# A change to a kernel

A Trainium2 kernel in raw Bass. Each change is traced through the code before it is run; then its result is given, and at the end why.

## The inputs

From the reference program:

~~~python
kernel_name = 'mk_adaln_d1_jaxref_r2_e56152'
_drawn_inputs = setup_inputs
def setup_inputs(seed: int=0):
    np.random.seed(seed)
    _w = jnp.asarray
    def _L0_attn_setup():
        import jax, jax.numpy as jnp
        import numpy as np
        EPS = 1e-12
        key = jax.random.key(seed)
        k1, k2 = jax.random.split(key)
        b, n, d = (4, 2048, 512)
        x = jax.random.normal(k1, (b, n, d), dtype=jnp.float32)
        W_qkva = jax.random.normal(k2, (3 * d, d), dtype=jnp.float32) * 0.02
        gamma = jnp.ones((d,), dtype=jnp.float32)
        return {'x': x, 'W_qkva': W_qkva, 'gamma': gamma}
    _L0_attn_in = _L0_attn_setup()
    def _L0_ffn_setup():
        import jax, jax.numpy as jnp
        import numpy as np
        BLOCK = 16
        _GRID = jnp.array([0.0, 0.5, 1.0, 1.5, 2.0, 3.0, 4.0, 6.0], dtype=jnp.float32)
        _MID = jnp.array([0.25, 0.75, 1.25, 1.75, 2.5, 3.5, 5.0], dtype=jnp.float32)
        def fp4_quant_dequant(x):
            shape = x.shape
            xb = x.reshape(shape[:-1] + (shape[-1] // BLOCK, BLOCK))
            scale = jnp.max(jnp.abs(xb), axis=-1, keepdims=True) / 6.0
            scale = jnp.maximum(scale, jnp.float32(1e-12))
            xn = xb / scale
            idx = jnp.searchsorted(_MID, jnp.abs(xn))
            q = _GRID[idx] * jnp.sign(xn) * scale
            return q.reshape(shape)
        def fp4_linear(x, w):
            xq = fp4_quant_dequant(x)
            wq = fp4_quant_dequant(w)
            return jnp.einsum('bsk,nk->bsn', xq, wq)
        key = jax.random.key(seed)
        k1, k2, k3, k4 = jax.random.split(key, 4)
        H, I = (512, 1408)
        x = jax.random.normal(k1, (4, 2048, H), dtype=jnp.float32)
        w_gate = jax.random.normal(k2, (I, H), dtype=jnp.float32) * 0.02
        w_up = jax.random.normal(k3, (I, H), dtype=jnp.float32) * 0.02
        w_down = jax.random.normal(k4, (H, I), dtype=jnp.float32) * 0.02
        return {'x': x, 'w_gate': w_gate, 'w_up': w_up, 'w_down': w_down}
    _L0_ffn_in = _L0_ffn_setup()
    _L0_c = _w((lambda *s: np.random.randn(*s).astype(np.float32) * 0.05)(2, 512))
    _L0_wmod = _w((lambda *s: np.random.randn(*s).astype(np.float32) * 0.05)(512, 6 * 512) * 512 ** (-0.5))
    _d = {'L0_attn_x': _L0_attn_in['x'], 'L0_attn_W_qkva': _L0_attn_in['W_qkva'], 'L0_attn_gamma': _L0_attn_in['gamma'], 'L0_ffn_w_gate': _L0_ffn_in['w_gate'], 'L0_ffn_w_up': _L0_ffn_in['w_up'], 'L0_ffn_w_down': _L0_ffn_in['w_down'], 'L0_c': _L0_c, 'L0_wmod': _L0_wmod}
    _x0 = _d['L0_attn_x']
    _d['L0_attn_x'] = jax.random.normal(jax.random.fold_in(jax.random.key(seed), 1), (2, 4096, 512), dtype=_x0.dtype)
    del _x0
    return _d
def setup_inputs(seed=0):
    import zlib
    import numpy as np
    out = dict(_drawn_inputs(seed))
    spreads = {'L0_attn_gamma': (1.0, 0.6)}
    factors = {'L0_ffn_w_gate': 2.689}
    for name, (base, spread) in spreads.items():
        noise = np.random.default_rng([zlib.crc32(name.encode()), seed]).standard_normal(out[name].shape)
        drawn = base * np.exp(spread * noise) if base else spread * noise
        out[name] = jnp.asarray(drawn.astype(out[name].dtype))
    for name, factor in factors.items():
        out[name] = (out[name] * factor).astype(out[name].dtype)
    return out
~~~

## The kernel

This version passes the check below. Parts that the changes do not touch are left out, as marked.

~~~python
from contextlib import ExitStack
import concourse.bass as bass
from concourse import mybir
ALU = mybir.AluOpType
ACT = mybir.ActivationFunctionType
AX = mybir.AxisListType
F32 = mybir.dt.float32
F16 = mybir.dt.float16
I32 = mybir.dt.int32
P = 128
LN_EPS = 1e-5
NORM_EPS = 1e-12
SCALE_EPS = 1e-12
BLOCK = 16
EXPONENT = 0x7F800000
HALF_BIT = 0x00400000
U_BITS = 10
X_BITS = 14
H_BITS = 12
MAGIC = 1.5 * 2.0 ** 22
Z_FACTOR = 2.0 ** 22 - 1.0
def adaln_block_kernel(nc, x, w_qkva, gamma, w_gate, w_up, w_down, c, w_mod, out):
    B, S, D = x.shape
    F = w_gate.shape[0]
    KD = D // P
    KF = F // P
    GT = 512
    NJ = GT // P
    NG = S // GT
    NT = S // P
    CH = D // P
    NQ = 3 * CH
    CHUNKS = [(s, min(GT, F - s)) for s in range(0, F, GT)]
    NC = len(CHUNKS)
    NBX, NBF = D // BLOCK, F // BLOCK
    ARENA = 24576
    assert D == GT and F % P == 0 and NC == 3 and NG % 2 == 0 and NT % 2 == 0
    x1_dram = nc.dram_tensor("x1_scratch", (B, S, D), F32, kind="Internal").ap()
# ... lines 39 to 42 left out
    with ExitStack() as ctx:
        def sb(name, shape, dt=F32):
            return ctx.enter_context(nc.sbuf_tensor(name, shape, dt))
        def sem(name):
            return ctx.enter_context(nc.semaphore(name))
        wq_hi, wq_lo = (sb(f"wq_{h}", [P, KD, 3 * D], F16) for h in ("hi", "lo"))
        wgu_flat = [sb(f"wgu_{h}", [P, KD * 2 * F], F16) for h in ("hi", "lo")]
        wd_flat = [sb(f"wd_{h}", [P, KF * D], F16) for h in ("hi", "lo")]
        wgu_hi, wgu_lo = (t[:, :].rearrange("p (k n) -> p k n", k=KD) for t in wgu_flat)
        wd_hi, wd_lo = (t[:, :].rearrange("p (k n) -> p k n", k=KF) for t in wd_flat)
# ... lines 53 to 57 left out
        NV = (B + 1) * KD
# ... lines 59 to 69 left out
        arena = sb("arena", [P, ARENA])
        used = [0]
        def view(n):
            used[0] += n
            assert used[0] <= ARENA, used[0]
            return arena[:, used[0] - n:used[0]]
        bank = [ctx.enter_context(nc.psum_tensor(f"bank{n}", [P, 512], F32)) for n in range(8)]
        LEAD = 3
        def wait(eng, s, value):
            if not (isinstance(value, int) and value <= 0):
                eng.wait_ge(s, value)
        def groups(eng, body):
            for b in range(B):
                for g in range(LEAD):
                    body(b * NG + g, g % 2, b, g == 0, False, "gate, up")
                middle = "down" if b == B - 1 else "gate, up"
                with eng.Fori(b * NG + LEAD, b * NG + NG - 3, 2) as i:
                    body(i, 1, b, False, False, middle)
                    body(i + 1, 0, b, False, False, middle)
                for g in range(NG - 3, NG):
                    body(b * NG + g, g % 2, b, False, g == NG - 1,
                         None if b == B - 1 and g == NG - 1 else middle)
        def tiles(eng, body):
            for b in range(B):
# ... lines 94 to 100 left out
                body(b * NT + NT - 2, 0, b, False, False, after, after)
                body(b * NT + NT - 1, 1, b, False, True, after, after)
        wmod = view(KD * 6 * D).rearrange("p (n k m) -> p n k m", n=6, k=KD)
        wq_nat = view(NQ * D).rearrange("p (n k) -> p n k", n=NQ)
# ... lines 105 to 107 left out
        u = [None, None]
        uT_hi = [view(KD * GT // 2).bitcast(F16).rearrange("p (k t) -> p k t", k=KD) for _ in range(2)]
        uT_lo = [view(KD * GT // 2).bitcast(F16).rearrange("p (k t) -> p k t", k=KD) for _ in range(2)]
        xr = view(NJ * D).rearrange("p (j d) -> p j d", j=NJ)
        w_raw, w_exp = view(F), view(F)
# ... lines 113 to 122 left out
        raw_gate, raw_up = (t[:, :].bitcast(F32) for t in wgu_flat)
        raw_down = [t[:, :].bitcast(F32) for t in wd_flat]
        bn = sb("bn", [P, 2, NJ, 6])
        mv = sb("mv", [P, 2, NJ, 2])
        rstd = sb("rstd", [P, 2, NJ])
        shift = sb("shift", [P, 2, NJ])
        ssq = sb("ssq", [P, 2, NJ])
        rnorm = sb("rnorm", [P, 2, NJ])
        c_loaded, wq_loaded = sem("c_loaded"), sem("wq_loaded")
        wmod_loaded = [sem(f"wmod_loaded{n}") for n in range(6)]
        ident_zero, ident_ready = sem("ident_zero"), sem("ident_ready")
        silu_ready, c_wide_ready = sem("silu_ready"), sem("c_wide_ready")
        mod_ready, mod_copied = sem("mod_ready"), sem("mod_copied")
        vec_turned = sem("vec_turned")
        ga_turned, setup_step = sem("ga_turned"), sem("setup_step")
        max_ready, max_all = sem("max_ready"), sem("max_all")
        gamma_scaled = sem("gamma_scaled")
        wq_turned, wq_hi_ready, wq_split = sem("wq_turned"), sem("wq_hi_ready"), sem("wq_split")
        raw_loaded = [sem(f"raw_loaded{w}") for w in range(3)]
        wmax_ready, wmax_all, wk_ready = sem("wmax_ready"), sem("wmax_all"), sem("wk_ready")
        xs_loaded = [sem(f"xs_loaded{p}") for p in range(2)]
        xr_loaded, x1_stored = sem("xr_loaded"), sem("x1_stored")
        bn_ready, mv_ready = sem("bn_ready"), sem("mv_ready")
        var_ready, rstd_ready, mr_ready, shift_ready = sem("var_ready"), sem("rstd_ready"), sem("mr_ready"), sem("shift_ready")
        xhat_ready, ca_ready, h_ready = sem("xhat_ready"), sem("ca_ready"), sem("h_ready")
        ssq_ready, ssq_kept, pow_ready, rnorm_ready = sem("ssq_ready"), sem("ssq_kept"), sem("pow_ready"), sem("rnorm_ready")
        u_ready, uT_turned, uT_hi_ready, uT_ready = sem("u_ready"), sem("uT_turned"), sem("uT_hi_ready"), sem("uT_ready")
        a_ready, kv_ready, q_ready = sem("a_ready"), sem("kv_ready"), sem("q_ready")
        decay_ready, state_ready, mix_ready = sem("decay_ready"), sem("state_ready"), sem("mix_ready")
        mix_turned, x1_ready = sem("mix_turned"), sem("x1_ready")
        w_loaded = sem("w_loaded")
        w_amax_ready, w_s_ready, w_r_ready, w_z_ready = sem("w_amax_ready"), sem("w_s_ready"), sem("w_r_ready"), sem("w_z_ready")
        w_exp_ready, w_y_ready, w_t_ready, w_n_ready = sem("w_exp_ready"), sem("w_y_ready"), sem("w_t_ready"), sem("w_n_ready")
        w_sn_ready, w_dq_ready = sem("w_sn_ready"), sem("w_dq_ready")
        w_turned, w_hi_ready, w_lo_ready = sem("w_turned"), sem("w_hi_ready"), sem("w_lo_ready")
        NGA = B * NG
        q_bank, kv_bank, a_bank, t_bank = bank[0:2], bank[2:4], bank[4:6], bank[6:8]
        ROWS = ((1, one_ca, 1.0), (0, sa, 0.0), (4, one_cb, 1.0), (3, sbb, 0.0), (5, gb, 0.0))
        MOD = [(b, *row) for row in ROWS for b in range(B)]
        NMOD, NMIX = len(MOD), 2 * B
        assert KF == (B - 1) * NG + LEAD and CH == NG - LEAD - 1
        DOWN = [(k0, min(4, KF - k0)) for k0 in range(0, KF, 4)]
        def w_banks(kind):
            if kind == "gate, up":
                return [(D, lambda half, i, w=w: half[0][:, :, bass.ds(i * P + w * F, P)]) for w in range(2)]
            return [(nk * P, lambda half, i, k0=k0, nk=nk: half[1][:, k0:k0 + nk, bass.ds((i - KF) * P, P)])
                    for k0, nk in DOWN]
        def banks_before(i, kind):
            return 2 * i if kind == "gate, up" else (2 * KF - len(DOWN) * KF) + len(DOWN) * i
        def w_width(kind):
            return 2 * D if kind == "gate, up" else F
        with nc.Block() as block:
            @block.sync
            def _(sp):
                sp.dma_start(vec_rows[0:B * KD, :], c.rearrange("b (k p) -> (b k) p", p=P)).then_inc(c_loaded, 16)
                sp.dma_start(vec_rows[B * KD:NV, :], gamma.rearrange("(k p) -> k p", p=P)).then_inc(c_loaded, 16)
                sp.dma_start(wq_nat, w_qkva.rearrange("(n p) k -> p n k", p=P)).then_inc(wq_loaded, 16)
                w_mod_part = w_mod.rearrange("(k p) (n m) -> n p k m", p=P, n=6)
                for part in (1, 0):
                    sp.dma_start(wmod[:, part], w_mod_part[part]).then_inc(wmod_loaded[part], 16)
                sp.dma_start(xs[0], x_group[0]).then_inc(xs_loaded[0], 16)
                for part in (2, 4, 3, 5):
                    sp.dma_start(wmod[:, part], w_mod_part[part]).then_inc(wmod_loaded[part], 16)
                sp.dma_start(xs[1], x_group[1]).then_inc(xs_loaded[1], 16)
                for w, (raw, src) in enumerate(((raw_gate, w_gate), (raw_up, w_up))):
                    sp.dma_start(raw.rearrange("p (n k) -> p n k", k=D),
                                 src.rearrange("(n p) k -> p n k", p=P)).then_inc(raw_loaded[w], 16)
                w_down_tile = w_down.rearrange("(n p) k -> p n k", p=P)
                for half, raw in enumerate(raw_down):
                    sp.dma_start(raw.rearrange("p (n k) -> p n k", k=F),
                                 w_down_tile[:, half * CH // 2:(half + 1) * CH // 2, :]).then_inc(raw_loaded[2], 16)
                w_gate_tile = w_gate.rearrange("(n p) k -> n p k", p=P)
                w_up_tile = w_up.rearrange("(n p) k -> n p k", p=P)
                w_down_tile = w_down.rearrange("(n p) k -> n p k", p=P)
                sp.wait_ge(mod_ready, NMOD)
                sp.wait_ge(ga_turned, 1)
                def group(i, p, b, first, last, kind):
                    if kind:
                        wait(sp, w_turned, banks_before(i, kind))
                        if kind == "gate, up":
                            sp.dma_start(w_raw[:, 0:D], w_gate_tile[i]).then_inc(w_loaded, 16)
                            sp.dma_start(w_raw[:, D:2 * D], w_up_tile[i]).then_inc(w_loaded, 16)
                        else:
                            sp.dma_start(w_raw[:, 0:D], w_down_tile[i - KF][:, 0:D]).then_inc(w_loaded, 16)
                            sp.dma_start(w_raw[:, D:F], w_down_tile[i - KF][:, D:F]).then_inc(w_loaded, 16)
                    if not (isinstance(i, int) and i + 2 >= NGA):
                        sp.wait_ge(ssq_ready, NJ * (i + 1))
                        sp.dma_start(xs[p], x_group[i + 2]).then_inc(xs_loaded[p], 16)
                    if not (b == 0 and first):
                        sp.wait_ge(x1_ready, NJ * i)
                        sp.dma_start(x1_group[i - 1], xr).then_inc(x1_stored, 16)
                        sp.wait_ge(x1_stored, 16 * i)
                    sp.dma_start(xr, x_group[i]).then_inc(xr_loaded, 16)
                groups(sp, group)
                sp.wait_ge(x1_ready, NJ * NGA)
                sp.dma_start(x1_group[NGA - 1], xr).then_inc(x1_stored, 16)
                sp.wait_ge(x1_stored, 16 * NGA)
            @block.gpsimd
            def _(pool):
                pool.memset(ident[:, :], 0.0).then_inc(ident_zero, 1)
                for t, value in ((minus_half, -0.5), (minus_one, -1.0), (ln_eps, LN_EPS),
                                 (h_minus, -(2.0 ** (H_BITS - 1))), (spare, 1.0)):
                    pool.memset(t[:, :], value).then_inc(ident_zero, 1)
                pool.wait_ge(ident_zero, 6)
                pool.affine_select(out=ident[:, :], in_=ident[:, :], compare_op=ALU.not_equal, fill=1.0,
                                   base=0, pattern=[[-1, P]], channel_multiplier=1).then_inc(ident_ready, 1)
                pool.wait_ge(max_ready, 2)
                pool.partition_all_reduce(col("q_max", 2), col("q_part", 2), P,
                                          bass.bass_isa.ReduceOp.max).then_inc(max_all, 1)
                def adaln(i, p, b, after_shift=None):
                    pool.wait_ge(mv_ready, NJ * (i + 1))
                    pool.tensor_tensor(rstd[:, p, :], mv[:, p, :, 1], ln_eps[:, 0:NJ], ALU.add).then_inc(var_ready, 1)
                    pool.wait_ge(var_ready, i + 1)
                    pool.tensor_tensor(rstd[:, p, :], rstd[:, p, :], minus_half[:, 0:NJ], ALU.pow).then_inc(rstd_ready, 1)
                    pool.wait_ge(rstd_ready, i + 1)
                    pool.tensor_tensor(shift[:, p, :], mv[:, p, :, 0], rstd[:, p, :], ALU.mult).then_inc(mr_ready, 1)
                    pool.wait_ge(mr_ready, i + 1)
                    pool.tensor_tensor(shift[:, p, :], shift[:, p, :], minus_one[:, 0:NJ], ALU.mult).then_inc(shift_ready, 1)
                    if after_shift:
                        after_shift()
                    for j in range(NJ):
                        pool.wait_ge(xhat_ready, NJ * i + j + 1)
                        pool.tensor_tensor(u[p][:, j, :], u[p][:, j, :], one_ca[:, b, :], ALU.mult).then_inc(ca_ready, 1)
                        pool.wait_ge(ca_ready, NJ * i + j + 1)
                        pool.tensor_tensor(u[p][:, j, :], u[p][:, j, :], sa[:, b, :], ALU.add).then_inc(h_ready, 1)
                    pool.wait_ge(ssq_ready, NJ * (i + 1))
                    pool.tensor_tensor(spare[:, 0:1], spare[:, 1:2], spare[:, 2:3], ALU.mult)
                    pool.tensor_scalar(rnorm[:, p, :], ssq[:, p, :], NORM_EPS ** 2, None, ALU.max).then_inc(ssq_kept, 1)
                    pool.wait_ge(ssq_kept, i + 1)
                    pool.tensor_tensor(rnorm[:, p, :], rnorm[:, p, :], minus_half[:, 0:NJ], ALU.pow).then_inc(pow_ready, 1)
                    pool.wait_ge(pow_ready, i + 1)
                    pool.tensor_tensor(spare[:, 0:1], spare[:, 1:2], spare[:, 2:3], ALU.mult)
                    pool.tensor_scalar(rnorm[:, p, :], rnorm[:, p, :], float(D) ** 0.5 * 2.0 ** U_BITS, None,
                                       ALU.mult).then_inc(rnorm_ready, 1)
                adaln(0, 0, 0, lambda: pool.wait_ge(mod_copied, NMIX))
                pool.wait_ge(wmax_ready, 4)
                pool.partition_all_reduce(col("w_max", 4), col("w_part", 4), P,
                                          bass.bass_isa.ReduceOp.max).then_inc(wmax_all, 1)
                pool.wait_ge(wk_ready, 1)
                def w_scales(i, kind):
                    pool.wait_ge(w_r_ready, i + 1)
                    if kind == "gate, up":
                        s = w_s[:, 0:2 * NBX].rearrange("p (w n) -> p w n", w=2)
                        k = col("w_minus_k", 3)[:, 0:2].unsqueeze(2).broadcast_to([P, 2, NBX])
                    else:
                        s, k = w_s, col("w_minus_k", 3)[:, 2:3].broadcast_to([P, NBF])
                    pool.tensor_tensor(s, s, k, ALU.mult).then_inc(w_sn_ready, 1)
                def w_dequantise(i, kind):
                    n = w_width(kind)
                    pool.wait_ge(w_n_ready, i + 1)
                    pool.wait_ge(w_sn_ready, i + 1)
# ... lines 274 to 276 left out
                def group(i, p, b, first, last, kind):
                    if kind:
                        w_scales(i, kind)
                    if not (b == B - 1 and last):
                        adaln(i + 1, 1 - p, b + last)
                    if kind:
                        w_dequantise(i, kind)
                groups(pool, group)
            @block.scalar
            def _(act):
# ... lines 287 to 293 left out
                for n in range(KD * 3):
                    k, part = n // 3, n % 3
                    act.wait_ge(wq_turned, n + 1)
                    act.activation(wq_hi[:, k, part * D:(part + 1) * D], bank[4 + n % 4][:, :], ACT.Copy,
                                   scale=col("gamma_q", KD)[:, k:k + 1]).then_inc(wq_hi_ready, 1)
                def apply(i, p):
# ... lines 300 to 305 left out
                def squares(i, p):
                    for j in range(NJ):
                        act.wait_ge(h_ready, NJ * i + j + 1)
                        act.activation(xs[p][:, j, :], u[p][:, j, :], ACT.Square,
                                       accum_out=ssq[:, p, j:j + 1]).then_inc(ssq_ready, 1)
                def scale(i, p):
                    act.wait_ge(rnorm_ready, i + 1)
                    for j in range(NJ):
                        act.activation(u[p][:, j, :], u[p][:, j, :], ACT.Copy,
                                       scale=rnorm[:, p, j:j + 1]).then_inc(u_ready, 1)
# ... lines 316 to 321 left out
                def decays(i, m):
                    act.wait_ge(a_ready, CH * i + m + 1)
                    wait(act, state_ready, CH * i + m - 1)
                    act.activation(decay[m % 2], a_bank[m % 2][:, :], ACT.Sigmoid,
                                   scale=col("qkva_scale")).then_inc(decay_ready, 1)
                def w_y(i, kind):
                    act.wait_ge(w_exp_ready, i + 1)
                    n = w_width(kind)
                    act.activation(w_raw[:, 0:n], w_raw[:, 0:n], ACT.Copy, scale=2.0 ** -22).then_inc(w_y_ready, 1)
# ... lines 331 to 339 left out
                def group(i, p, b, first, last, kind):
                    more = not (b == B - 1 and last)
                    decays(i, 0)
                    if more:
                        apply(i + 1, 1 - p)
                    if kind:
                        w_y(i, kind)
                    if more:
                        squares(i + 1, 1 - p)
                    decays(i, 1)
                    if more:
                        scale(i + 1, 1 - p)
                    decays(i, 2)
                    if kind:
                        w_hi(i, kind)
                    if more:
                        hi(i + 1, 1 - p)
                    decays(i, 3)
                groups(act, group)
            @block.tensor
            def _(pe):
# ... lines 361 to 384 left out
                pe.wait_ge(wmod_loaded[2], 16)
                pe.wait_ge(max_ready, 1)
                for m in range(CH):
                    for k in range(KD):
                        last = pe.matmul(bank[3][:, m * B:(m + 1) * B], wmod[:, 2, k, m * P:(m + 1) * P], silu_c[:, k, :],
                                         start=(k == 0), stop=(k == KD - 1))
                last.then_inc(ga_turned, 1)
                for n in range(NMIX, NMOD):
                    modulation(n)
                pe.wait_ge(wq_split, KD * 3)
                def turn_u(i, p, ks):
                    for k in ks:
                        if k == 0:
                            pe.wait_ge(u_ready, NJ * (i + 1))
                        if k >= 2:
                            pe.wait_ge(uT_ready, KD * i + k - 1)
                        for j in range(NJ):
                            last = pe.transpose(t_bank[k % 2][:, j * P:(j + 1) * P], u[p][:, j, k * P:(k + 1) * P],
                                                ident[:, :])
                        last.then_inc(uT_turned, 1)
                def product(i, p, m, part, dst, ready):
                    at = slice(part * D + m * P, part * D + (m + 1) * P)
                    n = 0
                    for k in range(KD):
                        for w, v in ((wq_hi, uT_hi), (wq_hi, uT_lo), (wq_lo, uT_hi)):
                            last = pe.matmul(dst[m % 2][:, :], w[:, k, at], v[p][:, k, :],
                                             start=(n == 0), stop=(n == 3 * KD - 1))
                            n += 1
                    last.then_inc(ready, 1)
                def product_a(i, p, m):
                    if m == 0:
                        pe.wait_ge(uT_ready, KD * (i + 1))
                    wait(pe, mix_ready, CH * i + m - 1)
                    product(i, p, m, 2, a_bank, a_ready)
                def product_kv(i, p, m):
                    product(i, p, m, 1, kv_bank, kv_ready)
                def product_q(i, p, m):
                    product(i, p, m, 0, q_bank, q_ready)
                def turn_mix(i, p, js, end=False):
                    for j in js:
                        if j == 0:
                            pe.wait_ge(mix_ready, CH * (i + 1))
                        if j >= 2 or end:
                            pe.wait_ge(x1_ready, NJ * i + j - 1)
                        for m in range(CH):
                            last = pe.transpose(t_bank[j % 2][:, m * P:(m + 1) * P], mixT[p][:, m, j * P:(j + 1) * P],
                                                ident[:, :])
                        last.then_inc(mix_turned, 1)
                def turn_weight(i, kind, n, first):
                    if n == 0:
                        pe.wait_ge(w_dq_ready, i + 1)
                    if n < 2 and not first:
                        pe.wait_ge(x1_ready, NJ * i - 1 + n)
                    if n >= 2:
                        pe.wait_ge(w_lo_ready, banks_before(i, kind) + n - 1)
                    at = n * D
                    width = w_banks(kind)[n][0]
                    for m in range(width // P):
                        last = pe.transpose(t_bank[n % 2][:, m * P:(m + 1) * P], w_raw[:, at + m * P:at + (m + 1) * P],
                                            ident[:, :])
                    last.then_inc(w_turned, 1)
                turn_u(0, 0, range(KD))
                def group(i, p, b, first, last, kind):
                    more = not (b == B - 1 and last)
                    product_a(i, p, 0)
                    product_kv(i, p, 0)
                    product_q(i, p, 0)
                    if not (b == 0 and first):
                        turn_mix(i - 1, 1 - p, (0, 1))
                    product_a(i, p, 1)
                    product_kv(i, p, 1)
                    if not (b == 0 and first):
                        turn_mix(i - 1, 1 - p, (2, 3))
                    product_q(i, p, 1)
                    product_a(i, p, 2)
                    if kind:
                        turn_weight(i, kind, 0, b == 0 and first)
                        turn_weight(i, kind, 1, b == 0 and first)
                    product_kv(i, p, 2)
                    if kind == "down":
                        turn_weight(i, kind, 2, False)
                    product_q(i, p, 2)
                    if more:
                        pe.wait_ge(w_lo_ready, banks_before(i, kind) + len(w_banks(kind)))
                        turn_u(i + 1, 1 - p, (0, 1))
                    product_a(i, p, 3)
                    if more:
                        turn_u(i + 1, 1 - p, (2, 3))
                    product_kv(i, p, 3)
                    product_q(i, p, 3)
                groups(pe, group)
                turn_mix(NGA - 1, 1, range(NJ), True)
            @block.vector
            def _(dve):
                step = [0]
                def then(ins):
                    step[0] += 1
                    ins.then_inc(setup_step, 1)
                    dve.wait_ge(setup_step, step[0])
                def stats(i, p):
                    wait(dve, xs_loaded[p], 8 * (i - p) + 16)
                    wait(dve, shift_ready, i - 1)
                    for j in range(NJ):
                        dve.bn_stats(bn[:, p, j, :], xs[p][:, j, :]).then_inc(bn_ready, 1)
                def mean_var(i, p):
                    for j in range(NJ):
                        dve.bn_aggr(mv[:, p, j, :], bn[:, p, j, :]).then_inc(mv_ready, 1)
                def copy_modulation(n):
                    b, _, dst, add = MOD[n]
                    dve.wait_ge(mod_ready, n + 1)
                    dve.tensor_scalar(dst[:, b, :], bank[n % 3][:, :], add, None, ALU.add).then_inc(mod_copied, 1)
                def keep_away(g, tmp):
                    then(dve.tensor_scalar(tmp, g, -1.0, None, ALU.mult))
                    then(dve.scalar_tensor_tensor(tmp, g, 0.25, tmp, ALU.max, ALU.max))
                    then(dve.tensor_scalar(g, g, 0.0, 2.0, ALU.is_ge, ALU.mult))
                    then(dve.scalar_tensor_tensor(g, g, -1.0, tmp, ALU.add, ALU.mult))
                dve.wait_ge(vec_turned, 1)
                dve.wait_ge(silu_ready, 1)
                then(dve.tensor_copy(gamma_col[:, :], bank[3][:, B * KD:NV]))
                dve.tensor_reduce(col("q_part", 2)[:, 1:2], gamma_col[:, :], AX.X, ALU.max,
                                  apply_absolute_value=True).then_inc(max_ready, 1)
                dve.wait_ge(wq_loaded, 16)
                dve.tensor_reduce(col("q_part", 2)[:, 0:1], wq_nat, AX.XY, ALU.max,
                                  apply_absolute_value=True).then_inc(max_ready, 1)
                dve.wait_ge(max_all, 1)
                then(dve.tensor_scalar(col("bound"), col("q_max", 2)[:, 0:1], col("q_max", 2)[:, 1:2], 1e-30,
                                       ALU.mult, ALU.max))
                then(dve.tensor_scalar(col("two_over_p").bitcast(I32), col("bound").bitcast(I32), EXPONENT, EXPONENT,
                                       ALU.bitwise_and, ALU.bitwise_xor))
                dve.tensor_scalar(col("gamma_q", KD), gamma_col[:, :], col("two_over_p"), 2.0 ** (X_BITS - 1),
                                  ALU.mult, ALU.mult).then_inc(gamma_scaled, 1)
                then(dve.tensor_scalar(col("p").bitcast(I32), col("bound").bitcast(I32), EXPONENT, None,
                                       ALU.bitwise_and))
                then(dve.tensor_scalar(col("qkva_scale"), col("p"), 2.0 ** -(X_BITS + U_BITS), None, ALU.mult))
                dve.wait_ge(gamma_scaled, 1)
                for n in range(KD * 3):
                    k, part = n // 3, n % 3
                    at = slice(part * D, (part + 1) * D)
                    dve.wait_ge(wq_hi_ready, n + 1)
                    dve.scalar_tensor_tensor(wq_lo[:, k, at], bank[4 + n % 4][:, :], col("gamma_q", KD)[:, k:k + 1],
                                             wq_hi[:, k, at], ALU.mult, ALU.subtract).then_inc(wq_split, 1)
                stats(0, 0)
                dve.wait_ge(bn_ready, NJ)
                mean_var(0, 0)
                for n in range(NMIX):
                    copy_modulation(n)
                dve.wait_ge(ga_turned, 1)
                then(dve.tensor_copy(ga[:, :, :], bank[3][:, 0:CH * B].rearrange("p (c b) -> p c b", b=B)))
                keep_away(ga[:, :, :], ga_size)
                for _ in range(2):
                    then(dve.tensor_scalar(ga[:, :, :], ga[:, :, :], col("qkva_scale"), None, ALU.mult))
                copy_modulation(NMIX)
                stats(1, 1)
                dve.wait_ge(bn_ready, 2 * NJ)
                mean_var(1, 1)
                copy_modulation(NMIX + 1)
                for w, raw in enumerate((raw_gate, raw_up, *raw_down)):
                    dve.wait_ge(raw_loaded[min(w, 2)], 16 if w < 2 else 32)
                    dve.tensor_reduce(col("w_part", 4)[:, w:w + 1], raw, AX.X, ALU.max,
                                      apply_absolute_value=True).then_inc(wmax_ready, 1)
                    copy_modulation(NMIX + 2 + w)
                dve.wait_ge(wmax_all, 1)
                then(dve.tensor_tensor(col("w_max", 4)[:, 2:3], col("w_max", 4)[:, 2:3], col("w_max", 4)[:, 3:4], ALU.max))
                then(dve.tensor_scalar(col("w_bound", 3), col("w_max", 4)[:, 0:3], 1e-30, None, ALU.max))
# ... lines 549 to 560 left out
                def finish_modulation():
                    keep_away(gb[:, :, :], c_wide.rearrange("p k b m -> p (k b m)").rearrange("p (b d) -> p b d", b=B))
                    then(dve.tensor_reduce(col("cb_max", B), one_cb[:, :, :], AX.X, ALU.max, apply_absolute_value=True))
                    then(dve.tensor_reduce(col("sb_max", B), sbb[:, :, :], AX.X, ALU.max, apply_absolute_value=True))
                    then(dve.scalar_tensor_tensor(col("x_bound", B), col("cb_max", B), float(D) ** 0.5 * (1 + 2.0 ** -10),
                                                  col("sb_max", B), ALU.mult, ALU.add))
# ... lines 567 to 590 left out
                def add_x(i, js):
                    for j in js:
                        if j == 0:
                            wait(dve, xr_loaded, 16 * (i + 1))
                        dve.wait_ge(mix_turned, NJ * i + j + 1)
                        dve.tensor_tensor(xr[:, j, :], t_bank[j % 2][:, :], xr[:, j, :], ALU.add).then_inc(x1_ready, 1)
                def w_blocks(n):
                    return w_raw[:, 0:n].rearrange("p (b k) -> p b k", k=BLOCK)
                def w_normalise(i, kind):
# ... lines 600 to 603 left out
                    dve.tensor_reduce(w_s[:, 0:nb], w_blocks(n), AX.X, ALU.max,
                                      apply_absolute_value=True).then_inc(w_amax_ready, 1)
                    dve.wait_ge(w_amax_ready, i + 1)
                    dve.tensor_scalar(w_s[:, 0:nb], w_s[:, 0:nb], 1.0 / 6.0, SCALE_EPS, ALU.mult,
# ... lines 608 to 612 left out
                                             w_r[:, 0:nb].unsqueeze(2).broadcast_to([P, nb, BLOCK]),
                                             ALU.mult, ALU.mult).then_inc(w_z_ready, 1)
                    dve.wait_ge(w_z_ready, i + 1)
                    dve.tensor_scalar(w_exp[:, 0:n].bitcast(I32), w_raw[:, 0:n].bitcast(I32), EXPONENT, HALF_BIT,
                                      ALU.bitwise_and, ALU.bitwise_or).then_inc(w_exp_ready, 1)
                def w_round(i, kind):
                    n = w_width(kind)
                    dve.wait_ge(w_y_ready, i + 1)
                    dve.scalar_tensor_tensor(w_raw[:, 0:n], w_exp[:, 0:n], MAGIC, w_raw[:, 0:n], ALU.max,
                                             ALU.add).then_inc(w_t_ready, 1)
                    dve.wait_ge(w_t_ready, i + 1)
                    dve.scalar_tensor_tensor(w_raw[:, 0:n], w_exp[:, 0:n], MAGIC, w_raw[:, 0:n], ALU.max,
                                             ALU.subtract).then_inc(w_n_ready, 1)
                def w_lo(i, kind):
                    for n, (width, dst) in enumerate(w_banks(kind)):
                        dve.wait_ge(w_hi_ready, banks_before(i, kind) + n + 1)
                        dve.tensor_tensor(dst((wgu_lo, wd_lo), i), t_bank[n % 2][:, 0:width].rearrange("p (k m) -> p k m", m=P),
                                          dst((wgu_hi, wd_hi), i), ALU.subtract).then_inc(w_lo_ready, 1)
                def group(i, p, b, first, last, kind):
                    more = not (b == B - 1 and last)
                    if kind:
                        w_normalise(i, kind)
                    mix(i, p, b, 0, first)
                    if not (b == 0 and first):
                        add_x(i - 1, (0, 1))
                    if kind:
                        w_round(i, kind)
                    if not (b == 0 and first):
                        add_x(i - 1, (2, 3))
                    mix(i, p, b, 1, first)
                    if kind:
                        w_lo(i, kind)
                    mix(i, p, b, 2, first)
                    if more:
                        lo(i + 1, 1 - p)
                    if not (isinstance(i, int) and i + 2 >= NGA):
                        stats(i + 2, p)
                    mix(i, p, b, 3, first)
                    if not (isinstance(i, int) and i + 2 >= NGA):
                        mean_var(i + 2, p)
                groups(dve, group)
                add_x(NGA - 1, range(NJ))
        used[0] = 0
        xn_in = [view(D) for _ in range(2)]
        x_res = [view(D) for _ in range(2)]
        xn = [view(D) for _ in range(2)]
        y_x, e_x = view(D), view(D)
        s_x = [view(NBX) for _ in range(2)]
        r_x, sn_x = view(NBX), [view(NBX) for _ in range(2)]
        xT_hi = [view(D // 2).bitcast(F16).rearrange("p (k t) -> p k t", k=KD) for _ in range(2)]
        xT_lo = [view(D // 2).bitcast(F16).rearrange("p (k t) -> p k t", k=KD) for _ in range(2)]
        h = [view(F) for _ in range(2)]
        y_h, e_h = view(F), view(F)
        s_h = [view(NBF) for _ in range(2)]
        r_h, sn_h = view(NBF), [view(NBF) for _ in range(2)]
        hT_hi = [view(F // 2).bitcast(F16).rearrange("p (k t) -> p k t", k=KF) for _ in range(2)]
        hT_lo = [view(F // 2).bitcast(F16).rearrange("p (k t) -> p k t", k=KF) for _ in range(2)]
        gated = [view(D) for _ in range(2)]
        fst = view(32).rearrange("p (t n) -> p t n", t=2)
        BN, MEAN, VAR, RSTD, MR, SMAX, TWO_P, PH, DSC, HK = (slice(0, 6), slice(6, 7), slice(7, 8), slice(8, 9),
                                                         slice(9, 10), slice(10, 11), slice(11, 12), slice(12, 13),
                                                         slice(13, 14), slice(14, 15))
        NTA = B * NT
        g_bank, up_bank, ft_bank, d_bank = bank[0:2], bank[2:4], bank[4:7], bank[7]
        HT = [(k0, min(4, KF - k0)) for k0 in range(0, KF, 4)]
        assert len(HT) == NC
        f_loaded = [sem(f"f_loaded{p}") for p in range(2)]
        r_loaded = [sem(f"r_loaded{p}") for p in range(2)]
        o_stored = [sem(f"o_stored{p}") for p in range(2)]
        names = ("fbn fmv fvar frstd fmr fshift fxhat fcb fh xamax xs_ xr_ xz xy xe xt xn_ xsn xq xturn xhi xlo "
                 "gate up silu hid hamax hs hr hsmax htwo hp hz hy he ht hn hk hsn hq dsc hturn hhi hlo down gat fout")
        F_ = {n: sem("f_" + n) for n in names.split()}
        with nc.Block() as block:
            @block.sync
            def _(sp):
                sp.dma_start(xn_in[0], x1_tile[0]).then_inc(f_loaded[0], 16)
                sp.dma_start(xn_in[1], x1_tile[1]).then_inc(f_loaded[1], 16)
                def tile(i, p, more=True, start=False):
                    if more:
                        sp.wait_ge(F_["fxhat"], i + 2)
                        sp.dma_start(xn_in[1 - p], x1_tile[i + 3]).then_inc(f_loaded[1 - p], 16)
                    if not start:
                        sp.wait_ge(F_["fout"], i)
                        sp.dma_start(out_tile[i - 1], gated[1 - p]).then_inc(o_stored[1 - p], 16)
                    wait(sp, F_["fout"], i - 1)
                    sp.dma_start(x_res[p], x1_tile[i]).then_inc(r_loaded[p], 16)
                sp.wait_ge(F_["fxhat"], 1)
                sp.dma_start(xn_in[0], x1_tile[2]).then_inc(f_loaded[0], 16)
                for t in range(LEAD):
                    tile(t, t % 2, True, t == 0)
                with sp.Fori(LEAD, NTA - 5, 2) as i:
                    tile(i, 1)
                    tile(i + 1, 0)
                for t in range(NTA - 5, NTA):
                    tile(t, t % 2, t + 3 < NTA)
                sp.wait_ge(F_["fout"], NTA)
                sp.dma_start(out_tile[NTA - 1], gated[1]).then_inc(o_stored[1], 16)
                for p in range(2):
                    sp.wait_ge(o_stored[p], 8 * NTA)
            @block.gpsimd
            def _(pool):
                def shifts(i, p):
                    st = fst[:, p, :]
                    pool.wait_ge(F_["fmv"], i + 1)
                    pool.tensor_tensor(st[:, RSTD], st[:, VAR], ln_eps[:, 0:1], ALU.add).then_inc(F_["fvar"], 1)
                    pool.wait_ge(F_["fvar"], i + 1)
                    pool.tensor_tensor(st[:, RSTD], st[:, RSTD], minus_half[:, 0:1], ALU.pow).then_inc(F_["frstd"], 1)
                    pool.wait_ge(F_["frstd"], i + 1)
                    pool.tensor_tensor(st[:, MR], st[:, MEAN], st[:, RSTD], ALU.mult).then_inc(F_["fmr"], 1)
                    pool.wait_ge(F_["fmr"], i + 1)
                    pool.tensor_tensor(st[:, MR], st[:, MR], minus_one[:, 0:1], ALU.mult).then_inc(F_["fshift"], 1)
                def adaln(i, p, b):
                    pool.wait_ge(F_["fxhat"], i + 1)
                    pool.tensor_tensor(xn[p], xn[p], one_cb[:, b, :], ALU.mult).then_inc(F_["fcb"], 1)
                    pool.wait_ge(F_["fcb"], i + 1)
                    pool.tensor_tensor(xn[p], xn[p], sbb[:, b, :], ALU.add).then_inc(F_["fh"], 1)
                def xq(i, p, b):
                    pool.wait_ge(F_["xs_"], i + 1)
                    pool.tensor_tensor(sn_x[p], s_x[p], col("x_minus_k", B)[:, b:b + 1].broadcast_to([P, NBX]),
                                       ALU.mult).then_inc(F_["xsn"], 1)
                    pool.wait_ge(F_["xsn"], i + 1)
                    pool.wait_ge(F_["xn_"], i + 1)
                    pool.tensor_tensor(xn[p].rearrange("p (b k) -> p b k", k=BLOCK),
                                       e_x.rearrange("p (b k) -> p b k", k=BLOCK),
                                       sn_x[p].unsqueeze(2).broadcast_to([P, NBX, BLOCK]), ALU.mult).then_inc(F_["xq"], 1)
                def h_scales(i, p):
                    pool.wait_ge(F_["htwo"], i + 1)
                    wait(pool, F_["hq"], i - 1)
                    pool.tensor_tensor(fst[:, p, HK], fst[:, p, TWO_P], h_minus[:, 0:1], ALU.mult).then_inc(F_["hk"], 1)
                    pool.wait_ge(F_["hk"], i + 1)
                    pool.tensor_tensor(sn_h[p], s_h[p], fst[:, p, HK].broadcast_to([P, NBF]),
                                       ALU.mult).then_inc(F_["hsn"], 1)
                    pool.wait_ge(F_["hp"], i + 1)
                    wait(pool, F_["gat"], i - 1)
                    pool.tensor_tensor(fst[:, p, DSC], fst[:, p, PH], col("down_scale"), ALU.mult).then_inc(F_["dsc"], 1)
                def add_x(i, p):
                    pool.wait_ge(F_["gat"], i + 1)
                    wait(pool, r_loaded[p], 8 * (i - p) + 16)
                    pool.tensor_tensor(gated[p], gated[p], x_res[p], ALU.add).then_inc(F_["fout"], 1)
                for i in range(2):
                    shifts(i, i)
                    adaln(i, i, 0)
                xq(0, 0, 0)
                xq(1, 1, 0)
                shifts(2, 0)
                adaln(2, 0, 0)
                def tile(i, p, b, first, last, b2, b3):
                    h_scales(i, p)
                    if b3 is not None:
                        shifts(i + 3, 1 - p)
                    if b2 is not None:
                        xq(i + 2, p, b2)
                    if b3 is not None:
                        adaln(i + 3, 1 - p, b3)
                    if not (b == 0 and first):
                        add_x(i - 1, 1 - p)
                tiles(pool, tile)
                add_x(NTA - 1, 1)
            @block.scalar
            def _(act):
                def apply(i, p):
                    act.wait_ge(F_["fshift"], i + 1)
                    wait(act, f_loaded[p], 8 * (i - p) + 16)
                    wait(act, F_["xturn"], i - 1)
                    act.activation(xn[p], xn_in[p], ACT.Identity, scale=fst[:, p, RSTD],
                                   bias=fst[:, p, MR]).then_inc(F_["fxhat"], 1)
                def y_of_x(i, p):
                    act.wait_ge(F_["xz"], i + 1)
                    wait(act, F_["xn_"], i)
                    act.activation(y_x, xn[p], ACT.Copy, scale=2.0 ** -22).then_inc(F_["xy"], 1)
                def x_hi(i, p):
                    act.wait_ge(F_["xturn"], i + 1)
                    wait(act, F_["up"], NC * (i - 1))
                    act.activation(xT_hi[p].rearrange("p k t -> p (k t)"), ft_bank[0][:, :],
                                   ACT.Copy).then_inc(F_["xhi"], 1)
                def silu(i, p, b, n):
                    at, w = CHUNKS[n]
                    q = (p * NC + n) % 2
                    act.wait_ge(F_["gate"], NC * i + n + 1)
                    if n == 0:
                        wait(act, F_["hturn"], len(HT) * (i - 1))
                    act.activation(h[p][:, at:at + w], g_bank[q][:, 0:w], ACT.Silu,
                                   scale=col("gate_scale", B)[:, b:b + 1]).then_inc(F_["silu"], 1)
                def h_hi(i, p, n):
                    k0, nk = HT[n]
                    act.wait_ge(F_["hturn"], len(HT) * i + n + 1)
                    act.activation(hT_hi[p][:, k0:k0 + nk, :].rearrange("p k t -> p (k t)"),
                                   ft_bank[n][:, 0:nk * P], ACT.Copy).then_inc(F_["hhi"], 1)
                def y_of_h(i, p):
                    act.wait_ge(F_["hz"], i + 1)
                    wait(act, F_["hn"], i)
                    act.activation(y_h, h[p], ACT.Copy, scale=2.0 ** -22).then_inc(F_["hy"], 1)
                apply(0, 0)
                apply(1, 1)
                y_of_x(0, 0)
                x_hi(0, 0)
                y_of_x(1, 1)
                apply(2, 0)
                silu(0, 0, 0, 0)
                def tile(i, p, b, first, last, b2, b3):
                    silu(i, p, b, 1)
                    silu(i, p, b, 2)
                    if not (b == 0 and first):
                        for n in range(len(HT)):
                            h_hi(i - 1, 1 - p, n)
                    if not (b == B - 1 and last):
                        x_hi(i + 1, 1 - p)
                    y_of_h(i, p)
                    if b2 is not None:
                        y_of_x(i + 2, p)
                    if not (b == B - 1 and last):
                        silu(i + 1, 1 - p, b + last, 0)
                    if b3 is not None:
                        apply(i + 3, 1 - p)
                tiles(act, tile)
                for n in range(len(HT)):
                    h_hi(NTA - 1, 1, n)
# ... lines 830 to 853 left out
                def up(i, p, n):
                    product(i, p, n, 1, up_bank, F_["up"])
# ... lines 856 to 875 left out
                def tile(i, p, b, first, last, b2, b3):
                    gate(i, p, 0)
                    up(i, p, 0)
                    gate(i, p, 1)
                    up(i, p, 1)
                    gate(i, p, 2)
                    if not (b == 0 and first):
                        turn_h(i - 1, 1 - p)
                    up(i, p, 2)
                    if not (b == B - 1 and last):
                        turn_x(i + 1, 1 - p)
                    if not (b == 0 and first):
                        down(i - 1, 1 - p)
# ... lines 889 to 892 left out
            def _(dve):
# ... lines 894 to 898 left out
                def mean_var(i, p):
                    dve.bn_aggr(fst[:, p, 6:8], fst[:, p, BN]).then_inc(F_["fmv"], 1)
                def blocks(t):
                    return t.rearrange("p (b k) -> p b k", k=BLOCK)
                def x_max(i, p):
                    dve.wait_ge(F_["fh"], i + 1)
                    wait(dve, F_["xsn"], i - 1)
                    dve.tensor_reduce(s_x[p], blocks(xn[p]), AX.X, ALU.max,
                                      apply_absolute_value=True).then_inc(F_["xamax"], 1)
                def x_scale(i, p):
                    dve.wait_ge(F_["xamax"], i + 1)
                    dve.tensor_scalar(s_x[p], s_x[p], 1.0 / 6.0, SCALE_EPS, ALU.mult, ALU.max).then_inc(F_["xs_"], 1)
                def x_recip(i, p):
                    dve.wait_ge(F_["xs_"], i + 1)
                    dve.reciprocal(r_x, s_x[p]).then_inc(F_["xr_"], 1)
# ... lines 914 to 923 left out
                def x_magic(i, p):
                    dve.wait_ge(F_["xe"], i + 1)
                    dve.wait_ge(F_["xy"], i + 1)
                    dve.scalar_tensor_tensor(y_x, e_x, MAGIC, y_x, ALU.max, ALU.add).then_inc(F_["xt"], 1)
                def x_round(i, p):
                    dve.wait_ge(F_["xt"], i + 1)
                    dve.scalar_tensor_tensor(e_x, e_x, MAGIC, y_x, ALU.max, ALU.subtract).then_inc(F_["xn_"], 1)
                def quantise_x(i, p):
                    for step in (x_max, x_scale, x_recip, x_z, x_exponent, x_magic, x_round):
                        step(i, p)
                def x_lo(i, p):
                    dve.wait_ge(F_["xhi"], i + 1)
                    dve.tensor_tensor(xT_lo[p].rearrange("p k t -> p (k t)"), ft_bank[0][:, :],
                                      xT_hi[p].rearrange("p k t -> p (k t)"), ALU.subtract).then_inc(F_["xlo"], 1)
# ... lines 938 to 944 left out
                def h_max(i, p):
                    dve.wait_ge(F_["hid"], NC * (i + 1))
                    wait(dve, F_["hsn"], i - 1)
                    dve.tensor_reduce(s_h[p], blocks(h[p]), AX.X, ALU.max,
                                      apply_absolute_value=True).then_inc(F_["hamax"], 1)
                def h_scale(i, p):
                    dve.wait_ge(F_["hamax"], i + 1)
                    dve.tensor_scalar(s_h[p], s_h[p], 1.0 / 6.0, SCALE_EPS, ALU.mult, ALU.max).then_inc(F_["hs"], 1)
                def h_largest(i, p):
                    dve.wait_ge(F_["hs"], i + 1)
                    wait(dve, F_["dsc"], i - 1)
                    dve.tensor_reduce(fst[:, p, SMAX], s_h[p], AX.X, ALU.max).then_inc(F_["hsmax"], 1)
                def h_recip(i, p):
                    dve.wait_ge(F_["hs"], i + 1)
                    dve.reciprocal(r_h, s_h[p]).then_inc(F_["hr"], 1)
# ... lines 960 to 971 left out
                def h_exponent(i, p):
                    dve.wait_ge(F_["hz"], i + 1)
                    dve.tensor_scalar(e_h.bitcast(I32), h[p].bitcast(I32), EXPONENT, HALF_BIT,
                                      ALU.bitwise_and, ALU.bitwise_or).then_inc(F_["he"], 1)
                def h_magic(i, p):
                    dve.wait_ge(F_["he"], i + 1)
                    dve.wait_ge(F_["hy"], i + 1)
                    dve.scalar_tensor_tensor(y_h, e_h, MAGIC, y_h, ALU.max, ALU.add).then_inc(F_["ht"], 1)
                def h_round(i, p):
                    dve.wait_ge(F_["ht"], i + 1)
                    dve.scalar_tensor_tensor(e_h, e_h, MAGIC, y_h, ALU.max, ALU.subtract).then_inc(F_["hn"], 1)
# ... lines 983 to 1009 left out
                def tile(i, p, b, first, last, b2, b3):
                    hidden(i, p, b, 1)
                    if not (b == 0 and first):
                        for n in range(len(HT)):
                            h_lo(i - 1, 1 - p, n)
                    hidden(i, p, b, 2)
                    if not (b == B - 1 and last):
                        x_lo(i + 1, 1 - p)
                    def x_step(step):
                        if b2 is not None:
                            step(i + 2, p)
                    h_max(i, p)
                    x_step(x_max)
                    h_scale(i, p)
                    x_step(x_scale)
                    h_recip(i, p)
                    x_step(x_recip)
                    h_largest(i, p)
                    x_step(x_z)
                    h_power(i, p)
                    h_z(i, p)
                    x_step(x_exponent)
                    if b3 is not None:
                        stats(i + 3, 1 - p)
                    h_exponent(i, p)
                    x_step(x_magic)
                    h_magic(i, p)
                    if b3 is not None:
                        mean_var(i + 3, 1 - p)
                    x_step(x_round)
                    if not (b == B - 1 and last):
                        hidden(i + 1, 1 - p, b + last, 0)
                    h_round(i, p)
                    if not (b == 0 and first):
                        gate_out(i - 1, 1 - p, b - first)
                    h_quantised(i, p)
# ... lines 1046 to 1049 left out
_INS = ['L0_attn_x', 'L0_attn_W_qkva', 'L0_attn_gamma', 'L0_ffn_w_gate', 'L0_ffn_w_up', 'L0_ffn_w_down', 'L0_c',
        'L0_wmod']
_OUTS = [((2, 4096, 512), 'float32')]
def kernel(**inputs):
# ... lines 1054 to 1059 left out
    for name in _INS:
        a = _np.ascontiguousarray(inputs[name])
        arrays[f"in_{name}_dram"] = a
        args.append(nc.dram_tensor(f"in_{name}_dram", a.shape, _mybir.dt.from_np(a.dtype), kind="ExternalInput").ap())
    for i, (shape, dtype) in enumerate(_OUTS):
        dt = _mybir.dt.from_np(_np.dtype(dtype))
        args.append(nc.dram_tensor(f"out_{i}_dram", shape, dt, kind="ExternalOutput").ap())
# ... lines 1067 to 1071 left out
~~~

## The check

Each version is built for the chip and then run in the instruction-level simulator with its race detector on. The run must end, and the outputs must be finite and agree with the reference within bounds. A version can fail by a data race, a semaphore race, a deadlock, NaN or inf, wrong values, a read of memory that it has not written, or a refusal by the build. The simulator fills memory that was never written with NaN and refuses most reads of bytes that still belong to an earlier tile.

## Change 1, to the kernel above

~~~diff
--- before.py
+++ after.py
@@ -195,6 +195,8 @@
                 w_up_tile = w_up.rearrange("(n p) k -> n p k", p=P)
                 w_down_tile = w_down.rearrange("(n p) k -> n p k", p=P)
                 sp.wait_ge(mod_ready, NMOD)
+                sp.dma_start(u[0].rearrange("p j d -> p (j d)")[:, 0:256].bitcast(F16).rearrange("p (c r) -> p c r", r=P),
+                             wq_hi[:, 0, 0:D], transpose=True).then_inc(xr_loaded, 16)
                 sp.wait_ge(ga_turned, 1)
                 def group(i, p, b, first, last, kind):
                     if kind:
@@ -457,20 +459,20 @@
                         turn_mix(i - 1, 1 - p, (2, 3))
                     product_q(i, p, 1)
                     product_a(i, p, 2)
+                    product_kv(i, p, 2)
                     if kind:
                         turn_weight(i, kind, 0, b == 0 and first)
                         turn_weight(i, kind, 1, b == 0 and first)
-                    product_kv(i, p, 2)
+                    product_q(i, p, 2)
                     if kind == "down":
                         turn_weight(i, kind, 2, False)
-                    product_q(i, p, 2)
+                    product_a(i, p, 3)
                     if more:
                         pe.wait_ge(w_lo_ready, banks_before(i, kind) + len(w_banks(kind)))
                         turn_u(i + 1, 1 - p, (0, 1))
-                    product_a(i, p, 3)
+                    product_kv(i, p, 3)
                     if more:
                         turn_u(i + 1, 1 - p, (2, 3))
-                    product_kv(i, p, 3)
                     product_q(i, p, 3)
                 groups(pe, group)
                 turn_mix(NGA - 1, 1, range(NJ), True)
~~~

### Trace

1. The diff, hunk by hunk.
 - Hunk 1, sync queue: after `sp.wait_ge(mod_ready, NMOD)`, a transposing DMA from `wq_hi[:, 0, 0:D]` (F16, [128, 512]) into the first 256 fp32 words of `u[0]`, seen as F16 [128, 4, 128]. It adds 16 to `xr_loaded`.
 - Hunk 2, tensor queue, `group`: `product_kv(i, p, 2)` moves above the weight turns, `product_q(i, p, 2)` above the third weight turn, `product_a(i, p, 3)` above `turn_u(..., (0, 1))`, and `product_kv(i, p, 3)` above `turn_u(..., (2, 3))`. Banks q 0-1, kv 2-3, a 4-5, t 6-7.

2. Operands of the new DMA. Bytes match: 256 words are 512 F16 elements, 1024 bytes per partition on both sides. The Trainium skill's DMA page asks for an SP or ACT queue, a 2-byte dtype, an SBUF destination and a partition count that is a multiple of 16; all hold. The 3-D destination form is the builder's affair and is not settled by the printed lines. No other transposing DMA is printed, so no second transpose stream meets it.

3. Source bytes. Are they written before the read? `wq_hi` k=0, part 0 is written by ACT at n=0. Wq turns use `bank[4 + n % 4]`, so reuse of a bank would need its earlier readers to finish, but the PE lines (361 to 384) are left out and `modulation` with them. The source order stays open.

4. Destination bytes: who else uses `u[0]`? Group 0 has p=0. ACT's `apply(0, 0)` is partly hidden, but pool's `adaln(0, 0, 0)` prints `pool.tensor_tensor(u[p][:, j, :], u[p][:, j, :], one_ca...)` and the `sa` add. ACT's `scale(0, 0)` rewrites `u[0]` in place, incrementing `u_ready`. PE's `turn_u(0, 0, range(KD))` then reads it: j=0, k=0..3 cover words 0 to 511 of row j=0. The DMA writes words 0 to 255 of that same row, so k=0 and k=1 of j=0 overlap.

5. Does any wait order the DMA against these? It is issued at `mod_ready` = NMOD = 10, incremented by PE modulations. After its last modulation PE waits only for `wq_split` at 12 and `u_ready` at 4, then reads `u[0]`. Neither is raised by the DMA. The DMA's only increment goes to `xr_loaded`, whose printed waiter is DVE's `add_x`. In the other direction, SP does not wait for `u_ready` or `uT_turned` before issuing it. So the DMA write and PE's transposes are unordered both ways. Against ACT's `scale(0, 0)`, `mod_ready` at 10 implies nothing printed about `u_ready`, so that pair is unordered too. The overlap in time is likely: PE goes on to `turn_u` right after the modulation that releases SP, while a DMA takes about 2 µs to complete.

6. Could `u[0]` be merely scratch at that moment? No: group 0's `u` must survive until the turn, and the next legitimate writer of `u[0]` is group 2's apply. The write lands on live data.

7. The count on `xr_loaded`. Passing code: `wait(dve, xr_loaded, 16 * (i + 1))`, one DMA per group. Now the transpose gives 16, and `xr` of group 0 brings it to 32. For `add_x(0, ...)` in group 1 the wait is 16, met by the transpose alone. On the count of `xr_loaded` alone, the DVE add and the load into `xr` lose their order. The offset persists: group i's wait of 16(i+1) is met before its own load. This is a second fault, later than step 5, since DVE reaches its first `add_x` only in group 1.

8. Hunk 2, deadlock question. `product_a(i, p, 3)` waits for `mix_ready` 4i+2, that is mix 0 and mix 1. DVE runs mix 1 before `w_lo`, and its kv 1 and q 1 precede on PE, so it can be met. ACT's `w_hi` follows `decays(i, 2)`, needing a 2, already issued. `turn_u` k=2 waits on `lo`, behind mix 2, whose q 2 is now earlier. No cycle appears.

9. Hunk 2, bank reuse. kv 2 and q 2 reuse index 0 after `product_a(i, p, 2)` waited for 4i+1 (mix 0). kv 3 and q 3 still follow `product_a(i, p, 3)`. The turns keep their own waits on banks 6 and 7. The reorder closes.

10. Weighing. The unordered write into live `u[0]` comes first and exists on every schedule. The miscounted `xr_loaded` wait follows; wrong values could follow either. A refusal of the 3-D transpose destination is a smaller possibility. The forecast is a data race on `u[0]`.

Verdict before the run: it fails with a data race (chance of passing: 3 in 100).

### Result

The version failed with a data race.

~~~text
RaceCondition: Single-core race (core 0)
WRITE(arena) without proper synchronization with prior op READ(arena) which is PE instruction #106, but this WRITE is only synchronized with PE instructions through #105. The current op is SDMA packets on HWDGE queue of SP (qSPDynamicHW) engines 0,1,2,3,4,5,6,7,8,9,10,11,12,13,14,15 (#15 on engine 0).
Prior Instruction I-2124 :  PE Matmult wait:S[u_ready]>=4 out=[dt.float32@bank6_set:[[512, 128], [1, 128]]] in=[dt.float32@ident_set:[[128, 128], [1, 128]], dt.float32@arena_set+12288:[[24576, 128], [1, 128]]] start_tensor_calc=True stop_tensor_calc=True is_transpose=True tile_size=(128, 128) tile_position=(0, 0) 
Current Instruction I-68 :  SP DmaTransposeAnt wait:S[mod_ready]>=10 out=[dt.float16@arena_set+24576:[[49152, 128], [128, 4], [1, 128]]] in=[dt.float16@wq_hi_set:[[6144, 128], [1, 512]]] tile_src_rows=16 tile_src_cols=128  update:S[xr_loaded]+=16
~~~

## Trying a fix

Step 5 found it: SP's I-68, released by `mod_ready` >= 10, writes the arena words at 12288 that PE #106 (I-2124, waiting `u_ready` >= 4) reads. Both the live destination and step 7's miscounted `xr_loaded` need mending; `xr`, before its first load, is free.

~~~diff
--- before.py
+++ after.py
@@ -142,5 +142,5 @@
         wmax_ready, wmax_all, wk_ready = sem("wmax_ready"), sem("wmax_all"), sem("wk_ready")
         xs_loaded = [sem(f"xs_loaded{p}") for p in range(2)]
-        xr_loaded, x1_stored = sem("xr_loaded"), sem("x1_stored")
+        xr_loaded, x1_stored, wq_flipped = sem("xr_loaded"), sem("x1_stored"), sem("wq_flipped")
         bn_ready, mv_ready = sem("bn_ready"), sem("mv_ready")
         var_ready, rstd_ready, mr_ready, shift_ready = sem("var_ready"), sem("rstd_ready"), sem("mr_ready"), sem("shift_ready")
@@ -196,7 +196,9 @@
                 w_down_tile = w_down.rearrange("(n p) k -> n p k", p=P)
                 sp.wait_ge(mod_ready, NMOD)
-                sp.dma_start(u[0].rearrange("p j d -> p (j d)")[:, 0:256].bitcast(F16).rearrange("p (c r) -> p c r", r=P),
-                             wq_hi[:, 0, 0:D], transpose=True).then_inc(xr_loaded, 16)
                 sp.wait_ge(ga_turned, 1)
+                sp.wait_ge(ssq_ready, NJ)
+                sp.dma_start(xr.rearrange("p j d -> p (j d)")[:, 0:256].bitcast(F16).rearrange("p (c r) -> p c r", r=P),
+                             wq_hi[:, 0, 0:D], transpose=True).then_inc(wq_flipped, 16)
+                sp.wait_ge(wq_flipped, 16)
                 def group(i, p, b, first, last, kind):
                     if kind:
~~~

The transpose now follows the waits that already protect group 0's load into `xr`, and `ssq_ready` at 4 also follows ACT's writes of `wq_hi`. SP waits for 16 on `wq_flipped` before loading `xr`, and `xr_loaded` counts one load per group again. No work behind `ssq_ready` needs a later SP transfer, so no deadlock appears. One semaphore more, and faults of the tensor reorder hidden so far, are the remaining risk; both look small. Chance of passing: 86 in 100.

The patched version passed the check.

The patched version passed in the simulator (not run on a chip). It cures the fault: the transpose and its place before the groups stay, with a dead destination and its own semaphore. No run tested the tensor reorder alone. Group 0's `w_raw` loads now wait for `ssq_ready` and `wq_flipped`, an overlap given up; placing the transpose inside `group`, just before the first `xr` load, should keep it (not run). Where `xr` lies in the arena stands in left-out lines; that it is free there rests on its first load, which follows the same waits, and on the passing run.

## Why change 1 failed

The deciding rule is that a write needs a semaphore path from every earlier read of the same bytes on another engine, directly or through other instructions. The Trainium skill's page "Trainium Architecture — The Big Picture" has engines synchronise only through semaphores and calls unsynchronised access to the same memory a real hazard, so a chip could lose part of `u[0]` (not run). Before the change no printed SP transfer named `u[0]`; the setup load of `wq_nat`, which starts at the same arena word, 12288, is issued before the loads of `wmod`. `u_ready` ordered ACT's scaling before the turn.

The trace in hindsight. Step 5 decided it and holds. Step 2's open doubt about the 3-D destination is settled: the build produced a `DmaTransposeAnt` with that form. Step 3 stays unsettled for the first placement; in the patched version `ssq_ready` comes from ACT after its writes of `wq_hi`, which closes it. Step 7's second fault, `xr_loaded` running 16 ahead so that `add_x` could pass before its own load, is real by the printed counts but was not reached in the failing run. The patched version lacks it, because `wq_flipped` counts the transpose. Steps 8 and 9 agree with the pass: the reordered tensor lines are untouched by the repair.

To carry over. When a DMA is added into a buffer another engine still uses, check which instruction raised the semaphore the DMA waits on, and whether every other access to those bytes is ordered before that increment or after the DMA's completion. A reader that still needs the old bytes must be ordered before. Also recount the waits of the semaphore it borrows.
